# A change to a kernel

A Trainium2 kernel in raw Bass. Each change is traced through the code before it is run; then its result is given, and at the end why.

## The inputs

From the reference program:

~~~python
kernel_name = 'mk_adaln_d2_jaxref_r8_0af8b9'
~~~

The reference program's inputs, by name, type and shape:

~~~text
L0_attn_x: float32 [4, 1024, 128]
L0_attn_qkv_w: float32 [128, 384]
L0_attn_qkv_b: float32 [384]
L0_attn_out_w: float32 [128, 128]
L0_attn_out_b: float32 [128]
L0_attn_proj: float32 [16, 8, 64]
L0_ffn_Wr: float32 [128, 64]
L0_ffn_br: float32 [64]
L0_ffn_Wup: float32 [64, 128, 32]
L0_ffn_bup: float32 [64, 32]
L0_ffn_Wgate: float32 [64, 128, 32]
L0_ffn_bgate: float32 [64, 32]
L0_ffn_Wdown: float32 [64, 32, 128]
L0_ffn_bdown: float32 [64, 128]
L0_c: float32 [4, 128]
L0_wmod: float32 [128, 768]
L1_attn_W_qkv: float32 [384, 128]
L1_attn_W_out: float32 [128, 128]
L1_attn_b_out: float32 [128]
L1_ffn_w_gate: float32 [352, 128]
L1_ffn_w_up: float32 [352, 128]
L1_ffn_w_down: float32 [128, 352]
L1_c: float32 [4, 128]
L1_wmod: float32 [128, 768]
~~~

## The kernel

This version passes the check below. Parts that the changes do not touch are left out, as marked.

~~~python
from contextlib import ExitStack
import concourse.bass as bass
from concourse import mybir
F32 = mybir.dt.float32
# ... lines 5 to 10 stand in the diff
ds = bass.ds
P = 128
NB = 4
L = 1024
T = NB * L
ST = 512
NC = L // P
WS = 64.0
NH, HD, MF = 16, 8, 64
E, HH = 64, 32
GS, NG = 64, T // 64
BUDGET = NG * 16
EBLK = E * HH // P
FS = 32768.0
LN_EPS = 1e-5
FIRST = 1
I_FF = 352
NBLK = [128, 128, 96]
QW = 6 * P + I_FF
class Chain:
    def __init__(self, eng, sem, turn=None, per=0, first=0):
        self.eng, self.sem, self.turn, self.per, self.n, self.first = eng, sem, turn, per, 0, first
    def __call__(self, ins):
        self.n += 1
        ins.then_inc(self.sem, 1)
        base = 0 if self.turn is None else self.turn * self.per
        self.eng.wait_ge(self.sem, base + self.first + self.n)
# ... lines 38 to 47 left out
def fp4_scales(nc, step, src, n, w):
    sc, rc = w["sc"][:, 0:n // 16], w["rc"][:, 0:n // 16]
    mx = w.get("mx", sc)
    step(nc.vector.tensor_reduce(mx, blocks(src), AX.X, ALU.max, apply_absolute_value=True))
    step(nc.vector.scalar_tensor_tensor(sc, mx, 1.0 / 6.0, w["tiny"][:, 0:n // 16], ALU.mult, ALU.max))
    return nc.vector.reciprocal(rc, sc)
def fp4_divide(nc, src, n, w):
    return nc.vector.scalar_tensor_tensor(blocks(w["xn"][:, 0:n]), blocks(src), 1.0 - 2.0 ** -24,
                                          by_block(w["rc"][:, 0:n // 16]), ALU.mult, ALU.mult)
def fp4_normalise(nc, step, src, n, w):
    step(fp4_scales(nc, step, src, n, w))
    return fp4_divide(nc, src, n, w)
NORMALISE_STEPS = 3
def fp4_grid(nc, step, n, w):
# ... lines 62 to 64 left out
    return nc.vector.tensor_tensor(xn, xn, m, ALU.add)
GRID_STEPS = 2
def fp4_scale(nc, step, dst, n, w):
    xn = w["xn"][:, 0:n]
    step(nc.vector.tensor_tensor(xn, xn, w["m"][:, 0:n], ALU.subtract))
    return nc.vector.tensor_tensor(blocks(dst), blocks(xn), by_block(w["sc"][:, 0:n // 16]), ALU.mult)
SCALE_STEPS = 1
def fp4_quant(nc, step, src, dst, n, w):
    step(fp4_normalise(nc, step, src, n, w))
    step(fp4_grid(nc, step, n, w))
    return fp4_scale(nc, step, dst, n, w)
def program(nc, x, qkv_w, qkv_b, out_w, out_b, proj, Wr, br, Wup, bup, Wgate, bgate, Wdown, bdown,
# ... lines 77 to 81 left out
    with ctx:
        def sb(name, shape, dt=F32):
            return ctx.enter_context(nc.sbuf_tensor(name, shape, dt))
        def scoped(stage, kept=()):
            taken = []
            def stand(dma=(), ahead=()):
                engines = (nc.sync, nc.scalar, nc.vector, nc.gpsimd)
                for i, h in enumerate(taken + list(ahead)):
                    engines[i % len(engines)].sem_inc(h, 16 if h in dma else FIRST)
                nc.all_engine_barrier()
            def clear():
                nums = sorted(h.num for h in taken + list(kept))
                runs = [n for n in nums if n - 1 not in nums]
                for first in runs:
                    last = next(n for n in nums if n >= first and n + 1 not in nums)
                    nc.gpsimd.sem_clear(range(first, last + 1))
                nc.all_engine_barrier()
            def sem(name):
                taken.append(stage.enter_context(nc.semaphore(name)))
# ... lines 101 to 103 left out
        banks = ctx.enter_context(nc.psum_tensor("bank", [P, 8, ST], F32))
# ... lines 105 to 126 left out
        RS = sb("RS", [P, T // 2])
        keys = sb("keys", [P, T // 2])
# ... lines 129 to 142 left out
        s_ahead = {n: ctx.enter_context(nc.semaphore("ahead_" + n)) for n in ("wzero", "preset", "wq", "ew", "wg")}
        n_ahead = dict.fromkeys(("wq", "ew", "wg"), 16)
        v1 = ahead.enter_context(nc.sbuf_tensor("v1", [P, 2, 2, 4, NH, 32], F32))
        wq_n, wu_f, wg_f = RS[:, 0:QW], keys[:], F2f[:]
        with ExitStack() as tmp:
            sem, stand = scoped(tmp)
            def tb(name, shape, dt=F32):
                return tmp.enter_context(nc.sbuf_tensor("prep_" + name, shape, dt))
            NU = T // ST
# ... lines 152 to 154 left out
            xin = tb("xin", [P, NU, 4, P])
            sq = [tb(f"sq{i}", [P, ST]) for i in range(2)]
            rs, hf = ([tb(f"{n}{i}", [P, ST]) for i in range(4)] for n in ("rs", "hf"))
            xn = [tb(f"xn{i}", [P, ST]) for i in range(NU)]
# ... lines 159 to 162 left out
            s_x = [sem(f"prep_x{i}") for i in range(NU)]
# ... lines 164 to 171 left out
            with nc.allow_non_contiguous_dma("small transposed weights"), nc.Block() as block:
                @block.sync
                def _(sp):
                    def load(which, dst, src):
                        sp.dma_start(dst, src).then_inc(s_[which], 16)
# ... lines 177 to 191 left out
                    def load_ahead(which, dst, src):
                        sp.dma_start(dst, src).then_inc(s_ahead[which], 16)
                        n_ahead[which] += 16
                    sp.wait_ge(s_x[NU - 1], 32)
                    sp.wait_ge(s_ahead["wzero"], FIRST + 1)
                    for i, w in enumerate((w_gate, w_up)):
                        for k, n in enumerate(NBLK):
# ... lines 199 to 207 left out
                def _(pool):
                    step = Chain(pool, s_["const"], first=FIRST)
                    step(nc.gpsimd.memset(ident[:], 1.0))
                    step(nc.gpsimd.affine_select(out=ident[:], in_=ident[:], compare_op=ALU.is_equal, fill=0.0,
                                                 base=0, pattern=[[-1, P]], channel_multiplier=1))
# ... lines 213 to 218 left out
                    for half in range(2):
                        tri = causal[P // 2 * half:P // 2 * half + P // 2, :]
                        step(nc.gpsimd.affine_select(out=tri, in_=tri, compare_op=ALU.is_ge, fill=0.0, base=0,
                                                     pattern=[[1, P // 2]], channel_multiplier=-1))
                    step(nc.gpsimd.memset(identb[:], 1.0))
                    step(nc.gpsimd.affine_select(out=identb[:], in_=identb[:], compare_op=ALU.is_equal, fill=0.0,
                                                 base=0, pattern=[[-1, P]], channel_multiplier=1))
                    step(nc.gpsimd.memset(above[:], 0.0))
                    for half in range(2):
                        tri = above[P // 2 * half:P // 2 * half + P // 2, :]
                        step(nc.gpsimd.affine_select(out=tri, in_=tri, compare_op=ALU.is_ge, fill=-3e38, base=0,
# ... lines 230 to 233 left out
                    for part in range(2):
                        v = spread[E * part:E * part + E, :, :].rearrange("p k (a c) -> p k a c", c=HH)
                        step(nc.gpsimd.affine_select(out=v, in_=v, compare_op=ALU.is_equal, fill=0.0, base=0,
# ... lines 237 to 245 left out
                def _(act):
# ... lines 247 to 264 left out
                    for i in range(NU):
                        act.dma_start(xin[:, i], x_t[4 * i:4 * i + 4].rearrange("s p d -> p s d")).then_inc(s_x[i], 16)
                    for u in range(NU):
# ... lines 268 to 275 left out
                    inverse_root(NU - 1)
                    for u in range(NU - 4, NU):
                        h_high(u)
                @block.tensor
                def _(pe):
# ... lines 281 to 297 left out
                    for u in range(NU):
# ... lines 299 to 311 left out
                    centre(NU - 1)
                    variance(NU - 2)
                    variance(NU - 1)
                @block.vector
                def _(dve):
# ... lines 317 to 323 left out
                    def h_full(u):
# ... lines 325 to 327 left out
                        nc.vector.tensor_scalar(hf[u % 4][:], xn[u][:], mod[:, 0, 1, b:b + 1], mod[:, 0, 0, b:b + 1],
                                                ALU.mult, ALU.add).then_inc(s_["h"], 1)
                    def h_low(u):
                        upto(dve, "hi", u + 1)
                        upto(dve, "h", u + 1)
                        nc.vector.tensor_tensor(Hlo[:, cols(u)], hf[u % 4][:], Hhi[:, cols(u)],
                                                ALU.subtract).then_inc(s_["lo"], 1)
                    columns(0)
                    upto(dve, "const", N_FIRST)
                    nc.vector.tensor_tensor(centre_w[:], ident[:], mean_w[:], ALU.subtract).then_inc(s_["cw"], 1)
                    for u in range(1, NU):
                        columns(u)
                        if u == 6:
                            upto(dve, "mod", 1)
                            step(nc.vector.tensor_copy(mod[:].rearrange("p l j b -> p (l j b)"), psMod[:, 0:12 * NB]))
                            step(nc.vector.tensor_scalar(mod[:, :, 1, :], mod[:, :, 1, :], 1.0, None, ALU.add))
                        if u > 2:
                            normalise(u - 3)
                        if u == 4:
                            upto(dve, "ce", 1)
                            nc.vector.tensor_scalar(ce[:], ce[:], 1.0, None, ALU.add).then_inc(s_["w"], 1)
# ... lines 349 to 354 left out
                    step(nc.vector.scalar_tensor_tensor(Wqkv[1][:], w0[:], WS, Wqkv[0][:], ALU.mult, ALU.subtract))
                    for u in range(3):
                        h_full(u)
                        h_low(u)
                        normalise(u + 5)
                    for u in range(3, NU):
                        h_full(u)
                        if u > 3:
                            h_low(u - 1)
                    h_low(NU - 1)
        SORTED_RUN = L // 2
        SORT_LOCAL = []
        size = 2
        while size <= SORTED_RUN:
            m = size // 2
            SORT_LOCAL.append((size, m > 1))
            while m > 1:
                SORT_LOCAL.append((m, False))
                m //= 2
            size *= 2
        MERGE = [(2 * SORTED_RUN >> i, i == 0) for i in range((2 * SORTED_RUN).bit_length() - 1)]
        def compare_exchange(dst, src, size, flip):
            a = src.rearrange("p (n k) -> p n k", k=size)
            o = dst.rearrange("p (n k) -> p n k", k=size)
            m = size // 2
            first, second = a[:, :, 0:m], a[:, :, m:size]
            if flip:
                second = second[:, :, ::-1]
# ... lines 383 to 399 stand in the diff
                    return tmp.enter_context(nc.sbuf_tensor(f"{tag}_{name}", shape, F32))
                self.sq, self.xn, self.rs = (tb(n, [P, ST]) for n in ("sq", "xn", "rs"))
                self.hf = self.sq
                self.pr = tb("pr", [P, 4, E])
                self.mx, self.sm, self.rc = (tb(n, [P, 4]) for n in ("mx", "sm", "rc"))
                self.s = {n: sem(f"{tag}_{n}") for n in (
                    "cen", "sq", "xc", "var", "ln", "rs", "xn", "h", "hi", "lo", "r", "lg", "ex", "pr", "t", "td",
                    "dve")}
            def done(self, u, name):
                return self.s[name], FIRST + u + 1
            def logits_taken(self, u):
                return self.s["dve"], FIRST + 4 * u + 1
            def centre(self, pe, ps, s, u):
                nc.tensor.matmul(ps, centre_w[:], XT[:, s * ST:(s + 1) * ST], start=True,
# ... lines 414 to 466 left out
            def modulate(self, eng, s, u, ops=nc.vector):
                b = s // 2
                eng.wait_ge(*self.done(u, "xn"))
                ops.tensor_scalar(self.hf[:], self.xn[:], mod[:, 0, 4, b:b + 1], mod[:, 0, 3, b:b + 1],
                                  ALU.mult, ALU.add).then_inc(self.s["h"], 1)
            def h_low(self, eng, s, u, ops=nc.vector):
                own = slice(s * ST, (s + 1) * ST)
                eng.wait_ge(*self.done(u, "hi"))
                eng.wait_ge(*self.done(u, "h"))
                ops.tensor_tensor(Hlo[:, own], self.hf[:], Hhi[:, own], ALU.subtract).then_inc(self.s["lo"], 1)
            def less_maximum(self, dve, ps, u):
# ... lines 478 to 482 left out
                step(nc.vector.scalar_tensor_tensor(
                    lg[:], ps[:, 0:4 * E].rearrange("p (c e) -> p c e", e=E), 1.0 / WS,
                    brb[:].unsqueeze(1).to_broadcast([P, 4, E]), ALU.mult, ALU.add))
                step(nc.vector.tensor_reduce(self.mx[:], lg[:], AX.X, ALU.max))
                nc.vector.tensor_tensor(lg[:], lg[:], self.mx[:].unsqueeze(2).to_broadcast([P, 4, E]),
                                        ALU.subtract).then_inc(self.s["lg"], 1)
            def divide_by_sum(self, dve, u):
# ... lines 490 to 492 left out
                step(nc.vector.tensor_reduce(self.sm[:], ex[:], AX.X, ALU.add))
# ... lines 494 to 496 left out
            def take_scores(self, dve, ps, s, u):
                dve.wait_ge(*self.done(u, "t"))
                nc.vector.tensor_copy(RS[:, s * 256:(s + 1) * 256], ps[:, 0:256]).then_inc(self.s["td"], 1)
        def causal_attention():
            NCH, NU, HT = T // P, T // ST, P // 2
            with ExitStack() as tmp:
                sem, stand = scoped(tmp, kept=s_ahead.values())
                def tb(name, shape):
                    return tmp.enter_context(nc.sbuf_tensor("att_" + name, shape, F32))
                q, k = ([tb(f"{n}{i}", [P, ST]) for i in range(2)] for n in "qk")
                qk = [tb(f"qk{i}", [P, 4, 4, P]) for i in range(2)]
                kt = [tb(f"kt{i}", [P, NH * MF]) for i in range(2)]
                am = tb("am", [P, 2, NH // 2, HT])
                Ss = [[tb(f"Ss{j}{i}", [P, 256]) for i in range(2)] for j in range(2)]
                ob = tb("ob", [P, 256])
                den, rd = tb("den", [P, NH]), tb("rd", [P, NH])
                ck = tb("ck", [P, P])
                cT, yt = tb("cT", [P, ST]), tb("yt", [P, ST])
                sorting = tb("sorting", [P, 4 * SORTED_RUN])
                pads = [sorting[:, i * SORTED_RUN:(i + 1) * SORTED_RUN] for i in range(2)]
                mg = sorting[:, 2 * SORTED_RUN:]
                v1f = v1[:].rearrange("p s j c h e -> p s j c (h e)")
                psF, psX, psO, psM = bank[0:4], bank[4:6], bank[6], bank[7]
                added = [psM[:, 256:ST], psO[:, 256:ST]]
                wr_f, bd_f, w1_f, wo1_f = tb("wr_f", [P, E]), tb("bd_f", [P, P]), tb("w1_f", [P, 3, P]), tb("wo1_f", [P, P])
                wq_q = RS[:, 3 * 256:3 * 256 + QW]
# ... lines 523 to 529 stand in the diff
                n_load = dict.fromkeys(s_load, 16)
                rt = Router("att_rt", tmp, sem)
                feats_out = lambda t: (s_["fe"], FIRST + 4 * t)
                keys_out = lambda t: (s_["kte"], FIRST + 2 * t)
                chunks_out = lambda t: (s_["O"], FIRST + t)
                states = lambda t: FIRST + t - t // NC
                SORTS = {}
                for a, counts in enumerate(([6, 6, 6, 6, 6, 5, 5, 5], [8, 8, 8, 7, 7, 7], [7, 6, 6])):
                    first = 0
                    for i, n in enumerate(counts):
                        SORTS[13 + 8 * a + i] = (a, first, n)
# ... lines 541 to 546 stand in the diff
                    def _(sp):
                        def load(which, dst, src):
                            sp.dma_start(dst, src).then_inc(s_load[which], 16)
                            n_load[which] += 16
                        load("w1", w1_f[:], W_qkv1.rearrange("(a p) d -> p a d", p=P))
                        load("w1", wo1_f[:], W_out1[:, :])
                        load("wr", wr_f[:], Wr[:, :])
                        load("wr", brb[:], br[:].partition_broadcast(P))
                        for part in range(2):
                            load("wr", bd_f[E * part:E * part + E, :], bdown[:, :])
                        for n in s_load:
                            sp.wait_ge(s_load[n], n_load[n])
                    @block.gpsimd
                    def _(pool):
                        step = Chain(pool, s_["pw"], first=FIRST)
                        pool.wait_ge(s_load["wr"], n_load["wr"])
                        pool.wait_ge(s_ahead["ew"], n_ahead["ew"])
                        for (hi, lo), src in ((Wrs, wr_f[:]), (bd, bd_f[:]), (Wu, wu_f)):
                            step(nc.gpsimd.tensor_scalar(src, src, WS, None, ALU.mult))
                            step(nc.gpsimd.tensor_copy(hi[:], src))
                            step(nc.gpsimd.tensor_tensor(lo[:], src, hi[:], ALU.subtract))
                        step(nc.gpsimd.tensor_scalar(bg[:], bg[:], WS, None, ALU.mult))
                        def residual(s):
# ... lines 570 to 579 stand in the diff
                            for i in range(4):
                                tk = slice(s * ST + i * P, s * ST + i * P + P)
                                m = split_mm(nc, ps[:, i * P:(i + 1) * P], Hhi[:, tk], Hlo[:, tk],
                                             Wqkv[0][:, 2 * P:3 * P], Wqkv[1][:, 2 * P:3 * P])
                            m.then_inc(s_["v"], 1)
                        def project(s, i, ps):
                            cols = slice(s * ST, (s + 1) * ST)
                            split_mm(nc, ps, Wqkv[0][:, i * P:(i + 1) * P], Wqkv[1][:, i * P:(i + 1) * P],
                                     Hhi[:, cols], Hlo[:, cols]).then_inc(s_["qk"], 1)
                        def tokens(t):
                            return slice(t % 4 * P, t % 4 * P + P)
                        def features(t):
                            s = t // 4
                            pe.wait_ge(s_["qke"], FIRST + 2 * s + 2)
# ... lines 594 to 612 left out
                        def v_of(t, j, h):
                            at = 32 * h - 16 * (h % 2)
                            return v1f[:, t // 4 % 2, j, t % 4, at:at + 32]
# ... lines 616 to 619 left out
                        def scores(t):
                            pe.wait_ge(s_["fe"], FIRST + 4 * t + 4)
                            pe.wait_ge(s_["me"], FIRST + t)
                            for p in range(NH // 2):
                                for j in range(2):
                                    own = slice(HT * j, HT * j + HT)
                                    for half in range(2):
                                        rows = slice(64 * half, 64 * half + 64)
                                        m = nc.tensor.matmul(psX[half][own, p * HT:(p + 1) * HT],
                                                             qk[t % 2][rows, p // 2, 2 + p % 2, own],
                                                             qk[t % 2][rows, p // 2, p % 2, own], start=half == 0, stop=True,
# ... lines 631 to 633 left out
                        def state(t):
                            pe.wait_ge(s_["vd"], FIRST + 2 * (t // 4) + 2)
# ... lines 636 to 648 left out
                        def from_state(t):
# ... lines 650 to 652 left out
                            for g in range(2):
                                for j in range(first, 2):
                                    for r in range(4):
                                        p = 4 * g + r
                                        nc.tensor.matmul(psO[32 * r:32 * r + 32, g * P + j * HT:g * P + j * HT + HT],
                                                         Ss[j][t % 2][:, p * 32:(p + 1) * 32],
                                                         qk[t % 2][:, p // 2, p % 2, j * HT:j * HT + HT],
# ... lines 660 to 679 left out
                        def back(t):
                            pe.wait_ge(s_["o2"], FIRST + t + 1)
                            nc.tensor.transpose(psM[:, 0:P], ck[:], ident[:]).then_inc(s_["C"], 1)
                        def out_proj(s):
                            pe.wait_ge(s_["cd"], FIRST + 4 * s + 4)
                            nc.tensor.matmul(psX[0], Wo0[:], cT[:], start=True, stop=True).then_inc(s_["Y"], 1)
                        def weights(t):
# ... lines 687 to 692 left out
                            if t in (8, 12):
                                i = (8, 12).index(t)
                                pe.wait_ge(s_["wq"], FIRST + 1)
                                for k, n in enumerate(NBLK):
# ... lines 697 to 700 left out
                            if t == 16:
                                for k, n in enumerate(NBLK):
# ... lines 703 to 705 left out
                        def even_bank_taken(t):
                            s, ph = t // 4, t % 4
                            if ph == 0 and s > 1:
                                pe.wait_ge(*rt.done(s - 2, "td"))
                            if ph == 1 and s > 0:
                                pe.wait_ge(s_["yd"], FIRST + s)
                            if ph == 2 and s > 0:
                                pe.wait_ge(*rt.done(s - 1, "ln"))
                            if ph == 3 and s > 0:
                                pe.wait_ge(*rt.logits_taken(s - 1))
                        def odd_bank_taken(t):
                            s, ph = t // 4, t % 4
# ... lines 718 to 720 left out
                            if ph == 1 and s + 1 < NU:
                                pe.wait_ge(s_["qke"], FIRST + 2 * s + 3)
                            if ph == 2 and s + 1 < NU:
                                pe.wait_ge(s_["qke"], FIRST + 2 * s + 4)
                            if ph == 3 and s + 1 < NU:
                                pe.wait_ge(s_["vd"], FIRST + 2 * s + 4)
                        def chunk(t):
                            s, ph = t // 4, t % 4
# ... lines 729 to 732 left out
                            if t > 1:
                                pe.wait_ge(s_["cd"], FIRST + t - 1)
                            state(t)
                            if t + 1 < NCH:
# ... lines 737 to 740 left out
                            if ph in (1, 2) and s > 0:
                                pe.wait_ge(s_["me"], FIRST + t + 1)
                            pe.wait_ge(s_["mo"], FIRST + t + 1)
                            if ph == 0:
                                weights(t)
                            if ph == 1 and s > 0:
                                out_proj(s - 1)
                            if ph == 2 and s > 0:
                                pe.wait_ge(s_["xu"], FIRST + s)
                                rt.centre(pe, psX[0], s - 1, s - 1)
                            if ph in (1, 2) and s + 1 < NU:
                                project(s + 1, ph - 1, psX[1])
                            if ph == 3 and s + 1 < NU:
# ... lines 754 to 758 left out
                            if ph == 0 and s > 1:
                                pe.wait_ge(s_["me"], FIRST + t + 1)
                                rt.scores_back(pe, psX[0], s - 2)
                            if ph == 2 and s > 0:
                                pe.wait_ge(*rt.done(s - 1, "xc"))
                                rt.variance(pe, psX[0], s - 1)
                            if ph == 3 and s > 0:
# ... lines 766 to 768 left out
                            if t + 1 < NCH:
# ... lines 770 to 778 left out
                        for t in range(NCH):
                            chunk(t)
                        pe.wait_ge(s_["Od"], FIRST + NCH)
                        pe.wait_ge(s_["cd"], FIRST + NCH - 1)
                        by_token(NCH - 1)
                        pe.wait_ge(*rt.logits_taken(NU - 2))
                        rt.scores_back(pe, psX[1], NU - 2)
                        back(NCH - 1)
                        out_proj(NU - 1)
                    @block.scalar
                    def _(act):
                        def projected(s, i, ps):
                            if s > 1:
                                act.wait_ge(s_["kt"], FIRST + 2 * (4 * s - 4))
                            act.wait_ge(s_["qk"], FIRST + 2 * s + i + 1)
                            nc.scalar.activation((q, k)[i][s % 2][:], ps, ACT.Identity, bias=bqk[:, i:i + 1],
                                                 scale=1.0 / WS).then_inc(s_["qke"], 1)
                        def features(t, r):
# ... lines 797 to 799 left out
                            nc.scalar.activation(qk[t % 2][:, r, :, :].rearrange("p a l -> p (a l)"), psF[r],
# ... lines 801 to 819 left out
                        def finished(t):
                            act.wait_ge(s_["Y"], FIRST + t // 4)
                            act.wait_ge(s_["C"], FIRST + t + 1)
                            nc.scalar.copy(cT[:, t % 4 * P:(t % 4 + 1) * P], psM[:, 0:P]).then_inc(s_["cd"], 1)
                        def gated(s):
                            act.wait_ge(s_["gates"], FIRST + 1)
                            act.wait_ge(s_["Y"], FIRST + s + 1)
                            act.wait_ge(s_["xu"], FIRST + s)
                            nc.scalar.activation(yt[:], psX[0], ACT.Identity, bias=ga_bo[:, 0, s // 2:s // 2 + 1],
                                                 scale=mod[:, 0, 2, s // 2:s // 2 + 1]).then_inc(s_["yd"], 1)
                        def chunk(t):
                            s, ph = t // 4, t % 4
                            masked(t)
                            for r in range(4):
                                if r == 2 and ph == 3 and s > 0:
                                    rt.h_high(act, s - 1, s - 1)
                                if t + 1 < NCH:
                                    features(t + 1, r)
                            if ph == 1 and s > 0:
                                gated(s - 1)
                            if ph == 2 and s > 0:
                                rt.square(act, psX[0], s - 1)
                                rt.centred(act, psX[0], s - 1)
                            if ph in (1, 2) and s + 1 < NU:
                                projected(s + 1, ph - 1, psX[1])
# ... lines 845 to 847 left out
                            if ph == 2 and s > 0:
                                rt.log_variance(act, psX[0], s - 1)
                            if t + 1 < NCH:
                                keys_by_token(t + 1)
                            if ph == 2 and s > 0:
                                rt.inverse_root(act, s - 1)
                            if ph == 3 and s > 0:
# ... lines 855 to 861 left out
                        for t in range(NCH):
                            chunk(t)
                        finished(NCH - 1)
                        gated(NU - 1)
                    @block.vector
                    def _(dve):
                        def values(s, ps):
# ... lines 869 to 873 left out
                            for j in range(2):
                                rows = slice(HT * j, HT * j + HT)
                                nc.vector.scalar_tensor_tensor(
# ... lines 877 to 879 left out
                                    ALU.add).then_inc(s_["vd"], 1)
# ... lines 881 to 887 left out
                        def state(t, j):
                            before = Ss[j][t % 2]
# ... lines 890 to 899 left out
                            else:
                                ins = nc.vector.tensor_tensor(behind[:], before[:], added[j], ALU.add)
                            ins.then_inc(s_[f"Sv{j}"], 1)
                        def divide(t):
                            res = psM[:, 0:256].rearrange("p (a c) -> p a c", c=16)
                            dve.wait_ge(s_["To"], FIRST + t + 1)
                            dve.wait_ge(s_["C"], FIRST + t)
                            nc.vector.tensor_scalar(den[:], res[:, :, HD], 1e-6, None, ALU.add).then_inc(s_["den"], 1)
                            dve.wait_ge(s_["den"], FIRST + t + 1)
                            nc.vector.reciprocal(rd[:], den[:]).then_inc(s_["rd"], 1)
                            dve.wait_ge(s_["rd"], FIRST + t + 1)
                            nc.vector.tensor_tensor(ck[:].rearrange("p (a c) -> p a c", c=HD), res[:, :, 0:HD],
                                                    rd[:].unsqueeze(2).to_broadcast([P, NH, HD]),
                                                    ALU.mult).then_inc(s_["o2"], 1)
                        def sort(t, part):
                            if t in SORTS:
# ... lines 916 to 922 stand in the diff
                                cut = [0, n // 4, n * 5 // 8, n]
                                for i in range(first + cut[part], first + cut[part + 1]):
                                    if i == 0:
                                        for a in range(2):
                                            dve.wait_ge(s_[f"sort{a}"], FIRST + len(SORT_LOCAL))
                                    dve.wait_ge(s_["mg"], FIRST + i)
                                    compare_exchange(pair[(i + 1) % 2], pair[i % 2], *MERGE[i]).then_inc(s_["mg"], 1)
                        prepare = Chain(dve, s_["w1"], first=FIRST)
                        def weights(t):
                            n = QW
                            if t == 4:
                                dve.wait_ge(s_["w1T"], FIRST + 1)
                                w1 = psX[1][:, 0:3 * P]
                                prepare(nc.vector.tensor_scalar(W1[0][:], w1, WS, None, ALU.mult))
                                nc.vector.scalar_tensor_tensor(W1[1][:], w1, WS, W1[0][:], ALU.mult, ALU.subtract)
                                nc.vector.tensor_copy(Wo1[:], psX[1][:, 3 * P:4 * P]).then_inc(s_["wqd"], 1)
                            if t == 1:
                                prepare(nc.vector.tensor_scalar(mod[:, :, 4, :], mod[:, :, 4, :], 1.0, None, ALU.add))
                                for j in (2, 5):
# ... lines 942 to 945 left out
                                    prepare(nc.vector.scalar_tensor_tensor(gate, sgn[:], 1.0, mag[:], ALU.subtract,
# ... lines 947 to 968 left out
                            if t in (10, 11):
                                half = slice((t - 10) * E * HH // 2, (t - 9) * E * HH // 2)
                                nc.vector.scalar_tensor_tensor(Wg[1][:, half], wg_f[:, half], WS, Wg[0][:, half],
                                                               ALU.mult, ALU.subtract)
                            if t == 16:
                                dve.wait_ge(s_["dn"], FIRST + 1)
                                for k, n in enumerate(NBLK):
# ... lines 976 to 978 left out
                        def chunk(t):
                            c, s, ph = t % NC, t // 4, t % 4
                            masked(t)
                            if ph == 3 and s > 0:
# ... lines 983 to 986 left out
                            sort(t, 0)
                            if t > 0:
                                divide(t - 1)
                            if ph == 0 and s > 1:
                                rt.divide_by_sum(dve, s - 2)
                            if ph == 3 and s + 1 < NU:
                                values(s + 1, psX[1])
                            sort(t, 1)
                            if ph == 3 and s > 0:
# ... lines 996 to 999 left out
                            if ph == 0 and s > 1:
                                rt.take_scores(dve, psX[0], s - 2, s - 2)
                            sort(t, 2)
                        values(0, psM)
                        for t in range(NCH):
                            chunk(t)
                        rt.divide_by_sum(dve, NU - 2)
                        divide(NCH - 1)
                        rt.take_scores(dve, psX[1], NU - 2, NU - 2)
                        own = slice((NU - 1) * ST, NU * ST)
                        dve.wait_ge(s_["yd"], FIRST + NU)
                        nc.vector.tensor_tensor(XT[:, own], XT[:, own], yt[:], ALU.add).then_inc(s_["xu"], 1)
        def experts(sem, ug, at, spare, route_done, beside):
            NT, AHEAD, NJ = T // ST, 2, EBLK // 4
            parts = ((slice(0, 3), slice(3, 6)), (slice(0, 2), slice(2, 5)))
            pg = [ug[:, at[i]:at[i] + parts[i][1].stop, :] for i in range(2)]
            rec, y = [ug[:, at[2], :], ug[:, at[3], :]], ug[:, at[4], :]
            hh = [RS[:, i * ST:(i + 1) * ST] for i in range(4)]
# ... lines 1018 to 1021 left out
            s_pg = [[sem(f"ex_pg{i}{part}") for part in "ab"] for i in range(2)]
# ... lines 1023 to 1036 left out
            def load(sp, t, j, part):
                own, base = parts[j % 2][part], 11 * (j // 2) + 6 * (j % 2)
                sp.dma_start(pg[j % 2][:, own, :], hidden[:, ds(t, 1), base + own.start:base + own.stop, :].rearrange(
                    "p t k c -> p (t k) c")).then_inc(s_pg[j % 2][part], 16)
            def on_sp(sp):
                def buffer_used(t, j, part):
                    for i in (2 * part, 2 * part + 1):
                        sp.wait_ge(s_hh[i], FIRST + t * 4 + j + 1)
                route_done(sp, 0)
                with sp.Fori(0, NT - 1) as t:
                    for j in range(NJ):
                        for part in range(2):
                            buffer_used(t, j, part)
                            load(sp, t + (j + 2) // NJ, (j + 2) % NJ, part)
                for j in range(NJ - 2):
                    for part in range(2):
                        buffer_used(NT - 1, j, part)
                        load(sp, NT - 1, j + 2, part)
            def on_pool(pool):
                for t in range(NT):
                    for j in range(NJ):
                        for part in range(2):
                            pool.wait_ge(s_pg[j % 2][part], 16 + 16 * (t * 2 + j // 2 + 1))
                            own = parts[j % 2][part]
                            if own.stop - own.start < 3:
                                continue
                            u, g = (pg[j % 2][:, own.stop - i, :] for i in (2, 1))
                            nc.gpsimd.tensor_tensor(u, u, g, ALU.mult).then_inc(s_pp, 1)
            def on_pe(pe):
# ... lines 1066 to 1073 left out
                def tile(t, j, b, before):
                    cols = ds(t * ST, ST)
                    if before is None:
                        route_done(pe, 0)
                    for k in range(EBLK + AHEAD):
# ... lines 1079 to 1096 left out
                        if before is not None and k == 5:
                            centre(t - 1)
                        if before is not None and k == 8:
                            upto(pe, s_dd, t + 1)
                            variance(t - 1)
                        if before is None:
# ... lines 1103 to 1106 left out
            def on_act(act):
# ... lines 1108 to 1119 left out
                def tile(t, j, b, before):
                    if before is not None:
                        normal(t - 1, before)
# ... lines 1123 to 1125 left out
            def on_dve(dve):
                def normalise(t, b):
# ... lines 1128 to 1132 left out
                    nc.vector.tensor_scalar(hf[:], xn[:], mod[:, 1, 1, ds(b, 1)], mod[:, 1, 0, ds(b, 1)],
                                            ALU.mult, ALU.add).then_inc(s_h, 1)
                def h_low(t):
                    own = ds(t * ST, ST)
                    upto(dve, s_hi, t + 1)
                    upto(dve, s_h, t + 1)
                    nc.vector.tensor_tensor(Hlo[:, own], hf[:], Hhi[:, own], ALU.subtract).then_inc(s_lo, 1)
                def tile(t, j, b, before):
                    cols = ds(t * ST, ST)
                    for k in range(EBLK):
# ... lines 1143 to 1151 left out
                        if k == 1:
                            upto(dve, s_D, t + 1)
                            nc.vector.tensor_scalar(rec[0][:], psD[:, :], FS * 1e-6, WS, ALU.add,
                                                    ALU.mult).then_inc(s_dd, 1)
                        if k in (2, 4, 6, 8):
                            part = slice((k // 2 - 1) * P, k // 2 * P)
                            upto(dve, s_dd, t + 1)
                            nc.vector.reciprocal(rec[1][:, part], rec[0][:, part]).then_inc(s_rec, 1)
                        if before is not None and k == 13:
                            normalise(t - 1, before)
                        if before is not None and k == EBLK - 1:
                            h_low(t - 1)
                        if before is None:
# ... lines 1165 to 1169 left out
                    nc.vector.scalar_tensor_tensor(XT[:, cols], y[:], mod[:, 0, 5, ds(b, 1)],
                                                   XT[:, cols], ALU.mult, ALU.add).then_inc(s_x, 1)
                tiles(dve, tile)
                normalise(NT - 1, NB - 1)
                h_low(NT - 1)
            return on_sp, on_pe, on_act, on_dve, on_pool, load, s_pg[0] + s_pg[1]
        def route():
# ... lines 1177 to 1180 left out
            BY_DVE = AT_SWAP + 10
            IN_ROUNDS, AHEAD = 14, 14
# ... lines 1183 to 1190 left out
            with ExitStack() as tmp:
                sem, stand = scoped(tmp)
                def tb(name, shape, dt=F32):
                    return tmp.enter_context(nc.sbuf_tensor("so_" + name, shape, dt))
# ... lines 1195 to 1200 left out
                key = [keys, tb("key1", [P, W])]
# ... lines 1202 to 1208 left out
                G, lo, pre, gm, chosen = (scr[:, 32 * i:32 * i + n] for i, n in enumerate((32, 1, 32, 32, 32)))
# ... lines 1210 to 1216 left out
                pads = [tb(f"pad{i}", [P, SORTED_RUN]) for i in range(2)]
                ug = tb("ug", [P, NU_ + NG_UG, ST])
                u = [ug[:, i, :] for i in range(NU_)]
                g = [ug[:, NU_ + i, :] for i in range(NG_UG)] + [t[:] for t in pads]
# ... lines 1221 to 1230 left out
                s_fl, s_fd, s_vh, s_vo, s_cg, s_cgt, s_ends, s_ofs, s_f, s_le, s_sorted, s_vr = (
                    sem("so_" + n) for n in ("fl", "fd", "vh", "vo", "cg", "cgt", "ends", "ofs", "f", "le", "sorted", "vr"))
                N_MASKS = 22
                last, LAST = NB - 1, T // ST - 1
                rt = Router("so_rt", tmp, sem)
# ... lines 1236 to 1254 left out
                def low_parts(dve, i):
                    cols = slice(*PIECES[i])
                    dve.wait_ge(s_f, FIRST + i + 1)
                    nc.vector.scalar_tensor_tensor(flo[:, cols], other[:, cols], FS, fhi[:, cols], ALU.mult,
                                                   ALU.subtract).then_inc(s_fl, 1)
# ... lines 1260 to 1263 left out
                def to_experts(pe, n):
# ... lines 1265 to 1269 left out
                    for part, src in enumerate((fhi, flo)):
                        out = slice(E * part, E * part + E)
# ... lines 1272 to 1315 left out
                ex_sp, ex_pe, ex_act, ex_dve, ex_pool, ex_load, s_pg = experts(
                    sem, ug, AT, [t[:] for t in (rt.sq, rt.rs, rt.xn, pads[0])],
                    route_done, beside)
                stand(dma=s_store + s_off + s_pg)
                with nc.allow_low_precision("counts up to 2048, exact in float16"), nc.Block() as block:
# ... lines 1321 to 1414 left out
                    def _(pe):
# ... lines 1416 to 1431 left out
                        at = BY_DVE + AHEAD
# ... lines 1433 to 1464 left out
                    def _(dve):
# ... lines 1466 to 1479 left out
                        def products(n):
                            nonlocal made_n
                            for m in range(made_n, made_n + n):
# ... lines 1483 to 1488 left out
                                nc.vector.scalar_tensor_tensor(made[i % NM][:], psG[m % 3][:, :], bg[:, k:k + 1],
                                                               u[i % NU_][:], ALU.add, ALU.mult).then_inc(s_made, 1)
# ... lines 1491 to 1495 left out
                        held = len(SORT_LOCAL) - n
# ... lines 1497 to 1504 left out
                        dve.wait_ge(s_sort, FIRST + len(SORT_LOCAL))
                        dve.wait_ge(s_held, FIRST + len(SORT_LOCAL) - HELD)
                        cur, at = key[0], 0
                        def exchange(size, flip, cols=slice(0, W)):
                            nonlocal cur, at
                            at = 1 - at
# ... lines 1511 to 1527 left out
                        cur, at = key[0], 0
# ... lines 1529 to 1538 left out
                        for r in range(ROUNDS):
# ... lines 1540 to 1543 left out
                            nc.vector.tensor_reduce(cnt[:], cmp_[:], AX.X, ALU.add).then_inc(s_cnt, 1)
# ... lines 1545 to 1557 left out
                        nc.vector.tensor_tensor(sel[:], pre, gt[:], ALU.add).then_inc(s_sel, 1)
# ... lines 1559 to 1593 left out
        def last_layer(H32):
            EPS = 1e-6
            NT, CH = T // ST, ST // P
            with ExitStack() as tmp:
                sem, stand = scoped(tmp)
                def tb(name, shape):
                    return tmp.enter_context(nc.sbuf_tensor("la_" + name, shape, F32))
# ... lines 1601 to 1604 left out
                dn, rd = tb("dn", [P, CH]), tb("rd", [P, CH])
                at, ot = ([tb(f"{n}{j}", [P, ST]) for j in range(2)] for n in ("at", "ot"))
# ... lines 1607 to 1626 left out
                def ff(name, shape, dt=F32):
                    return tmp.enter_context(nc.sbuf_tensor("ff_" + name, shape, dt))
# ... lines 1629 to 1645 left out
                s_hs, s_T1, s_xq, s_T2, s_e2, s_GU, s_sg, s_m, s_T3, s_e3, s_hq, s_Y, s_xo, s_T4, s_e4, s_out, s_dve = (
                    sem("ff_" + n) for n in ("hs", "T1", "xq", "T2", "e2", "GU", "sg", "m", "T3", "e3", "hq", "Y", "xo",
# ... lines 1648 to 1656 left out
                with nc.Block() as block:
                    @block.gpsimd
                    def _(pool):
                        for i in range(4):
                            nc.gpsimd.memset(vt[i][:, :, P:P + 1], 1.0).then_inc(s_["one"], 1)
                        for t in range(NT - 1):
                            w, n = work_h[t % 2], CH * I_FF
                            pool.wait_ge(s_round, FIRST + t + 1)
                            nc.gpsimd.tensor_tensor(w["xn"][:], w["xn"][:], w["m"][:], ALU.subtract).then_inc(s_grid, 1)
# ... lines 1666 to 1670 left out
                    def _(pe):
# ... lines 1672 to 1778 left out
                        def hidden_back(t, k, ps):
# ... lines 1780 to 1784 left out
                            for c in range(CH):
                                at = c * I_FF + k * P
# ... lines 1787 to 1981 left out
                    def _(dve):
                        def keys(g):
                            upto(dve, "v", g + 1)
                            upto(dve, "acc", g - 3)
                            nc.vector.tensor_scalar(kt[g % 4][:], psKV[g % 2].rearrange(
                                "p (i a e) -> p i a e", i=2, a=2)[:, :, 0, :], 0.0, WS * EPS, ALU.max,
                                ALU.add).then_inc(s_["k"], 1)
                        def queries(t):
                            upto(dve, "q", t + 1)
                            nc.vector.tensor_scalar(qT[:, t * ST:(t + 1) * ST], psQ, 0.0, WS * EPS, ALU.max,
                                                    ALU.add).then_inc(s_["qd"], 1)
# ... lines 1993 to 2001 left out
                        def divide(t):
# ... lines 2003 to 2008 left out
                            nc.vector.reciprocal(rd[:], dn[:]).then_inc(s_["rd"], 1)
# ... lines 2010 to 2014 left out
                            nc.vector.tensor_scalar(at[t % 2][:, (CH - 1) * P:ST], num[CH - 1][:, 0:P],
                                                    rd[:, CH - 1:CH], None, ALU.mult).then_inc(s_["at"], 1)
                        def add_x(t):
                            own = slice(t * ST, (t + 1) * ST)
                            upto(dve, "ot", t + 1)
                            nc.vector.tensor_tensor(XT[:, own], XT[:, own], ot[t % 2][:], ALU.add).then_inc(s_["x"], 1)
# ... lines 2021 to 2079 left out
                        def add_out(t):
# ... lines 2081 to 2083 left out
                            nc.vector.scalar_tensor_tensor(xo[:], psY[:, :], gate[:, t:t + 1], XT[:, t * ST:(t + 1) * ST],
                                                           ALU.mult, ALU.add).then_inc(s_xo, 1)
# ... lines 2086 to 2142 left out
def kernel(**inputs):
# ... lines 2144 to 2149 left out
    for name in _INS:
        a = _np.ascontiguousarray(inputs[name])
        arrays[f"in_{name}_dram"] = a
        args.append(nc.dram_tensor(f"in_{name}_dram", a.shape, _mybir.dt.from_np(a.dtype), kind="ExternalInput").ap())
    for i, (shape, dtype) in enumerate(_OUTS):
        dt = _mybir.dt.from_np(_np.dtype(dtype))
        args.append(nc.dram_tensor(f"out_{i}_dram", shape, dt, kind="ExternalOutput").ap())
# ... lines 2157 to 2159 left out
~~~

## The check

Each version is built for the chip and then run in the instruction-level simulator with its race detector on. The run must end, and the outputs must be finite and agree with the reference within bounds. A version can fail by a data race, a semaphore race, a deadlock, NaN or inf, wrong values, a read of memory that it has not written, or a refusal by the build. The simulator fills memory that was never written with NaN and refuses most reads of bytes that still belong to an earlier tile.

## Change 1, to the kernel above

~~~diff
--- before.py
+++ after.py
@@ -5,6 +5,7 @@
 F16 = mybir.dt.float16
 BF16 = mybir.dt.bfloat16
 U32 = mybir.dt.uint32
+I32 = mybir.dt.int32
 ALU = mybir.AluOpType
 ACT = mybir.ActivationFunctionType
 AX = mybir.AxisListType
@@ -383,17 +384,27 @@
             nc.vector.tensor_tensor(o[:, :, 0:m], first, second, ALU.max)
             return nc.vector.tensor_tensor(o[:, :, m:size], first, second, ALU.min)
         HELD = 19
-        def sort_local(dve, a, stepped, base, pads, scores_in, first, last):
+        def sort_tiles(a, i, pads):
             held = HELD if a == 2 else None
             own = slice(a * SORTED_RUN, (a + 1) * SORTED_RUN)
+            src = RS[:, own] if i == 0 else keys[:, own] if i == held else pads[(i + 1) % 2][:]
+            dst = keys[:, own] if i + 1 in (len(SORT_LOCAL), held) else pads[i % 2][:]
+            return dst, src
+        def halves(tile, size):
+            h = tile.rearrange("p (n k) -> p n k", k=size)
+            return h[:, :, 0:size // 2], h[:, :, size // 2:size]
+        def sort_local(dve, a, stepped, base, pads, scores_in, first, last, greater=None):
             for i in range(first, last):
                 if i == 0:
                     for ready in scores_in:
                         dve.wait_ge(*ready)
                 dve.wait_ge(stepped, base + i)
-                src = RS[:, own] if i == 0 else keys[:, own] if i == held else pads[(i + 1) % 2][:]
-                dst = keys[:, own] if i + 1 in (len(SORT_LOCAL), held) else pads[i % 2][:]
-                compare_exchange(dst, src, *SORT_LOCAL[i]).then_inc(stepped, 1)
+                dst, src = sort_tiles(a, i, pads)
+                if greater is not None and i == last - 1:
+                    size = SORT_LOCAL[i][0]
+                    nc.vector.tensor_tensor(halves(dst, size)[0], *halves(src, size), ALU.max).then_inc(greater, 1)
+                else:
+                    compare_exchange(dst, src, *SORT_LOCAL[i]).then_inc(stepped, 1)
         class Router:
             def __init__(self, tag, tmp, sem):
                 def tb(name, shape):
@@ -523,7 +534,7 @@
                 work = {"xn": tb("wq_xn", [P, QW]), "m": sorting, "tiny": tiny}
                 work |= {k: tb("wq_" + k, [P, QW // 16]) for k in ("sc", "rc")}
                 names = ("f", "fe", "kt", "kte", "S0", "S1", "Sv0", "Sv1", "Ae", "Ao", "me", "mo", "O", "Od", "To", "den",
-                         "rd", "o2", "C", "cd", "Y", "yd", "xu", "qk", "qke", "v", "vd", "sort0", "sort1", "sort2",
+                         "rd", "o2", "C", "cd", "Y", "yd", "xu", "qk", "qke", "v", "vd", "sort0", "sort1", "sort2", "greater", "both",
                          "mg", "gates", "w1T", "w1", "wq", "wqd", "gu", "dn", "pw")
                 s_ = {n: sem("att_" + n) for n in names}
                 s_load = {n: sem("att_load_" + n) for n in ("w1", "wr")}
@@ -541,6 +552,14 @@
                         first += n
                     assert first == (len(SORT_LOCAL) if a < 2 else HELD)
                 MERGES = {27: (0, 5), 28: (5, 5)}
+                SHARED = []
+                for t, (a, first, n) in sorted(SORTS.items()):
+                    cut = [0, n // 4, n * 5 // 8, n]
+                    for part in range(3):
+                        i = first + cut[part + 1] - 1
+                        if cut[part + 1] > cut[part] and i > 0 and not SORT_LOCAL[i][1]:
+                            SHARED.append((t, part, a, i))
+                both = tmp.enter_context(nc.sbuf_tensor("att_both", [P, SORTED_RUN // 2], I32))
                 stand(dma=list(s_load.values()))
                 with nc.allow_non_contiguous_dma("small transposed weights"), nc.Block() as block:
                     @block.sync
@@ -570,10 +589,32 @@
                             cols = slice(s * ST, (s + 1) * ST)
                             pool.wait_ge(s_["yd"], FIRST + s + 1)
                             nc.gpsimd.tensor_tensor(XT[:, cols], XT[:, cols], yt[:], ALU.add).then_inc(s_["xu"], 1)
-                        for s in range(NU - 1):
-                            residual(s)
-                            rt.modulate(pool, s, s, ops=nc.gpsimd)
-                            rt.h_low(pool, s, s, ops=nc.gpsimd)
+                        def lesser(t, part):
+                            for k, (at, p, a, i) in enumerate(SHARED):
+                                if (at, p) == (t, part):
+                                    dst, src = sort_tiles(a, i, pads)
+                                    size = SORT_LOCAL[i][0]
+                                    first, second = halves(src, size)
+                                    upper, lower = halves(dst, size)
+                                    total = both[:].rearrange("p (n k) -> p n k", k=size // 2)
+                                    pool.wait_ge(s_[f"sort{a}"], FIRST + i)
+                                    nc.gpsimd.tensor_tensor(total, first.bitcast(I32), second.bitcast(I32),
+                                                            ALU.add).then_inc(s_["both"], 1)
+                                    pool.wait_ge(s_["both"], FIRST + k + 1)
+                                    pool.wait_ge(s_["greater"], FIRST + k + 1)
+                                    nc.gpsimd.tensor_tensor(lower.bitcast(I32), total, upper.bitcast(I32),
+                                                            ALU.subtract).then_inc(s_[f"sort{a}"], 1)
+                        for t in range(4, NCH):
+                            s, ph = t // 4 - 1, t % 4
+                            if ph == 3:
+                                rt.modulate(pool, s, s, ops=nc.gpsimd)
+                            lesser(t, 0)
+                            if ph == 3:
+                                rt.h_low(pool, s, s, ops=nc.gpsimd)
+                            lesser(t, 1)
+                            if ph == 1:
+                                residual(s)
+                            lesser(t, 2)
                     @block.tensor
                     def _(pe):
                         def project_values(s, ps):
@@ -916,7 +957,8 @@
                                 a, first, n = SORTS[t]
                                 cut = [0, n // 4, n * 5 // 8, n]
                                 sort_local(dve, a, s_[f"sort{a}"], FIRST, pads, (rt.done(2 * a + 1, "td"),),
-                                           first + cut[part], first + cut[part + 1])
+                                           first + cut[part], first + cut[part + 1],
+                                           s_["greater"] if any(x[:2] == (t, part) for x in SHARED) else None)
                             if t in MERGES:
                                 first, n = MERGES[t]
                                 pair = (keys[:, 0:2 * SORTED_RUN], mg)
~~~

### Trace

1. The diff, hunk by hunk.
   - `I32` is added as a dtype name.
   - `sort_tiles` computes the (dst, src) pair that `sort_local` used to compute. `halves` splits a tile into its two half-blocks.
   - `sort_local` gains `greater`. With it, the last step of a segment has DVE write only the max half and increment `greater`, not `stepped`.
   - Semaphores `greater` and `both` are added.
   - `SHARED` lists (t, part, a, i), and tile `att_both` [128, 256] int32 is added.
   - The Pool loop now runs t = 4..31 with `lesser` interleaved among `modulate`, `h_low` and `residual`.
   - The DVE `sort` call passes `s_["greater"]` where the segment is in `SHARED`.

2. Constants. `SORTED_RUN` = 512, so sizes 2..512 give 1+2+...+9 = 45 steps. The counts are 45 for a=0 (t=13..20), 45 for a=1 (t=21..26) and 19 for a=2 (t=29..31), so the assert holds. For n=6, `cut` = [0,1,3,6]; for n=5, [0,1,3,5]; for n=8, [0,2,5,8].

3. First trips. At t=13 part 0 is i=0, excluded by `i > 0`. Part 1 ends at i=2, (2, False), which is shared with k=0. DVE waits sort0 >= FIRST+2, writes the upper half and increments `greater`. Pool waits sort0 >= FIRST+2, adds into `both`, waits both >= FIRST+1 and greater >= FIRST+1, subtracts into the lower half and increments sort0 to FIRST+3. Part 2 has DVE wait sort0 >= FIRST+3. Both readers of src are finished by then: DVE's max through `greater`, Pool's add through `both`. Inside one array the handover is sound, and each step still increments sort0 exactly once.

4. Do `k` and the semaphore values match? `SHARED` is built in sorted t, then part, and both engines walk it in that order, one increment each. Counts line up. Flipped steps are excluded, so `halves` needs no reversal.

5. Is the integer arithmetic legal and exact? All operands are int32 in SBUF. The Trainium skill's GPSIMD page gives an exact wrapping result for a `TENSOR_TENSOR` add with one 32-bit integer dtype, and says the ordinary elementwise path computes in fp32. It does not say which path `ALU.subtract` takes. If it were fp32, the recovered minima would lose low bits. This stays an open risk of wrong values.

6. Does the new Pool order deadlock? `residual(s)` runs at ph 1 after `lesser(t, 1)`. ACT's `gated(s-1)` is also at ph 1, and the PE needs `xu` only at ph 2. At t=5, yd reaches FIRST+1, xu follows, and t=6 consumes it. At ph 3 `modulate` precedes `lesser(t, 0)`. It needs `xn`, whose DVE line is left out (either 983-986, before `sort(t, 0)`, or 996-999, after `sort(t, 1)`). Only the later place would form a cycle. The printed structure does not decide it, though 996-999 fits `less_maximum` better. `h_low` needs `hi`, which ACT makes from `xn`, and `h`, already issued by Pool.

7. Reuse of `both`: the add of k+1 writes after the subtract of k read it. Within one array the add's wait on `sort{a}` covers that subtract, which raised it. The read after the write inside one k has its own wait.

8. The change of array from a=0 to a=1. The last a=0 segment is t=20 part 2: first=40, steps 43 and 44. Step 44 is (2, False), hence shared. `sort_tiles(0, 44, pads)` gives src = `pads[45 % 2]` = pads[1] and dst = keys. So Pool's add reads pads[1], and only sort0 = FIRST+45, both and later Pool increments show that the read is over.

9. What does DVE do next to pads[1]? At t=21 part 0 runs a=1, i=0 and i=1. Step 0 waits on `rt.done(3, "td")`, DVE's own increment from t=20, and sort1 >= FIRST, then writes pads[0]. Step 1 waits sort1 >= FIRST+1, raised by DVE's own step 0, then writes `pads[1 % 2]` = pads[1]. Neither waits on sort0. Formerly step 44 ran wholly on DVE, so step 1's wait on sort1, raised by DVE's own later step 0, covered its reads too. Now the reader is on another engine.

10. Is there an indirect order? After the step-44 add, Pool raises only `both`, sort0, then `both` and sort1 from `lesser(21, 1)` (`lesser(21, 0)` is empty, since i=1 is flipped), then xu from `residual(4)`. The sort1 increment belongs to part 1, later than the write. `residual(4)` comes later still, and the PE asks for that xu at t=22. `masked(21)` is left out, but it is fed by attention work from PE, ACT and DVE, which owes nothing to a Pool instruction after that add. Between the two accesses no printed wait closes the gap. A late Pool can read keys of array 1.

11. The other boundary: a=1's step 44 at t=26 also reads pads[1]. At t=27 the merge with i=0 waits both sort0 and sort1 >= FIRST+45, and a=2 starts at t=29 after that. That boundary is closed, and so is the merge's own reading of keys.

12. Space: `att_both` adds 1 KiB per partition. The total cannot be formed from the printed lines. Two semaphores are added, and that total is also not printed.

13. Weighing. The unordered pair, Pool's read of pads[1] in (t=20, a=0, i=44) against DVE's write of pads[1] in (t=21, a=1, i=1), follows from printed lines and exists on every build. The int32 subtract is a possible fault that would show only in final values. The ph 3 placement depends on unseen lines. The forecast is a data race reported on the sorting pad at the change from array 0 to array 1.

Verdict before the run: it fails with a data race (chance of passing: 12 in 100).

### Result

The version failed with a data race.

~~~text
RaceCondition: Single-core race (core 0)
WRITE(att_sorting) without proper synchronization with prior op READ(att_sorting) which is Pool instruction #93, but this WRITE is only synchronized with Pool instructions through #92.
Prior Instruction I-770 :  PL TensorTensor wait:S[att_sort0]>=45 out=[dt.int32@att_both_set:[[256, 128], [1, 256]]] in=[dt.int32@att_sorting_set+512:[[2048, 128], [2, 256]], dt.int32@att_sorting_set+513:[[2048, 128], [2, 256]]] op=AluOpType.add  update:S[att_both]++1
Current Instruction I-7854 : DVE TensorTensor wait:S[att_sort1]>=2 out=[dt.float32@att_sorting_set+512:[[2048, 128], [4, 128], [1, 2]]] in=[dt.float32@att_sorting_set:[[2048, 128], [4, 128], [1, 2]], dt.float32@att_sorting_set+3:[[2048, 128], [4, 128], [-1, 2]]] op=AluOpType.max 
~~~

## Trying a fix

Step 9 found this: prior instruction I-770 is step 44's add of array 0, waiting `att_sort0` >= 45; current I-7854 is array 1's step 1, waiting only `att_sort1` >= 2. Array 1 must first wait until `sort0` reaches `FIRST + len(SORT_LOCAL)`, raised after that add.

~~~diff
--- before.py
+++ after.py
@@ -957,5 +957,7 @@
                                 a, first, n = SORTS[t]
                                 cut = [0, n // 4, n * 5 // 8, n]
-                                sort_local(dve, a, s_[f"sort{a}"], FIRST, pads, (rt.done(2 * a + 1, "td"),),
+                                sort_local(dve, a, s_[f"sort{a}"], FIRST, pads,
+                                           (rt.done(2 * a + 1, "td"),
+                                            *((s_[f"sort{b}"], FIRST + len(SORT_LOCAL)) for b in range(a))),
                                            first + cut[part], first + cut[part + 1],
                                            s_["greater"] if any(x[:2] == (t, part) for x in SHARED) else None)
~~~

Array 1's step 0 now waits for 46 on `sort0`, which Pool's last subtract raises after its wait on `both`; the writes to the pads follow. DVE has already issued the matching `greater`, so no printed cycle arises. Array 2's added waits repeat what the merge already established. The counts and space are unchanged. The main remaining risk is whether the int32 subtract is exact; wrong values could have been hidden by the race. Chance of passing: 77 in 100.

The patched version passed the check.

The run confirms the forecast: the race is gone, no cycle arose and values agree within bounds. The patch cures the fault and keeps the sharing. It gives up the overlap of array 1's step 0, which writes `pads[0]`, with Pool's end of step 44; waiting before step 1 would do. Array 2's waits add no order. The int32 subtract is shown only within the check's bounds, not as exact (the patched version was not run on a chip).

## Why change 1 failed

The rule that decides the case comes from the message and the code: a write into a reused buffer must be ordered after another engine's read of it. Before the change DVE did both accesses to `pads[1]`, and step 1's wait on `sort1`, raised by DVE's own step 0 after step 44, covered step 44's reads.

A chip could be harmed too (not run): the Trainium skill's architecture page says that engines run in parallel and synchronize only through semaphores. A late Pool could then add keys of array 1.

The trace in hindsight. The forecast was right. Step 8 found the reader of `pads[1]`, and step 9 decided the case. Step 10 searched for an indirect order and found none, which the message confirms.

Step 6 rested on left-out lines for where `xn` is made, and guessed what the later ones hold. Step 10 rested on the unseen `masked(21)`. The patched version keeps the Pool order and passed, which settles the doubt about a cycle and, for this build, the space and semaphore totals of step 12. Step 5's int32 subtract is kept too and gives values within bounds in the simulator. For a chip its exactness stays open.

To carry over. When part of a step moves from one engine to another, list the last read of each reused buffer by the new engine. Check that the next writer on another engine, also at the change to another array with its own semaphore, is ordered after that read, by its own wait, by an earlier wait on its engine or through a chain of waits.
